# A change to a kernel

A Trainium2 kernel in Tile. Each change is traced through the code before it is run; then its result is given, and at the end why.

## The reference

~~~python
import numpy as np
import jax
import jax.numpy as jnp
def _softmax(x, axis=-1):
    return jax.nn.softmax(x, axis=axis)
def _gelu(x):
    return jax.nn.gelu(x, approximate=True)
def _silu(x):
    return jax.nn.silu(x)
def _sigmoid(x):
    return jax.nn.sigmoid(x)
def _layernorm(x, axis=-1, eps=1e-05):
    m = jnp.mean(x, axis=axis, keepdims=True)
    v = jnp.var(x, axis=axis, keepdims=True)
    return (x - m) / jnp.sqrt(v + eps)
def _scatter_add(tgt, idx, src, axis=0):
    return tgt.at[idx].add(src)
def _segment_sum(src, seg, n):
    return jax.ops.segment_sum(src, seg, n)
kernel_name = 'mk_prb_d1_jaxref_r8_73d949'
def setup_inputs(seed: int=0):
    np.random.seed(seed)
    _w = jnp.asarray
    def _L0_attn_setup():
        import jax, jax.numpy as jnp
        import numpy as np
        from math import sqrt
        ROPE_BASE = 6000.0
        def _rope_tables(seq_len, rope_dim, dtype):
            inv_freq = 1.0 / ROPE_BASE ** (jnp.arange(0, rope_dim, 2, dtype=jnp.float32) / rope_dim)
            t = jnp.arange(seq_len, dtype=jnp.float32)
            freqs = jnp.outer(t, inv_freq)
            emb = jnp.concatenate([freqs, freqs], axis=-1)
            return (jnp.cos(emb).astype(dtype), jnp.sin(emb).astype(dtype))
        def _rotate_half(x):
            x1, x2 = jnp.split(x, 2, axis=-1)
            return jnp.concatenate([-x2, x1], axis=-1)
        key = jax.random.key(seed)
        k1, k2, k3 = jax.random.split(key, 3)
        B, S, D = (2, 256, 128)
        H, DK = (16, 64)
        x = jax.random.normal(k1, (B, S, D), dtype=jnp.float32)
        W_qkv = jax.random.normal(k2, (3, H, DK, D), dtype=jnp.float32) * 0.02
        W_o = jax.random.normal(k3, (D, H * DK), dtype=jnp.float32) * 0.02
        return {'x': x, 'W_qkv': W_qkv, 'W_o': W_o}
    _L0_attn_in = _L0_attn_setup()
    def _L0_ffn_setup():
        import jax, jax.numpy as jnp
        import numpy as np
        TOP_K = 2
        key = jax.random.key(seed)
        ks = jax.random.split(key, 5)
        B, T, D, F, E = (2, 256, 128, 512, 8)
        x = jax.random.normal(ks[0], (B, T, D), dtype=jnp.float32)
        router_w = jax.random.normal(ks[1], (D, E + 1), dtype=jnp.float32) * 0.02
        router_b = jax.random.normal(ks[2], (E + 1,), dtype=jnp.float32) * 0.02
        w1 = jax.random.normal(ks[3], (E, D, F), dtype=jnp.float32) * 0.02
        w2 = jax.random.normal(ks[4], (E, F, D), dtype=jnp.float32) * 0.02
        return {'x': x, 'router_w': router_w, 'router_b': router_b, 'w1': w1, 'w2': w2}
    _L0_ffn_in = _L0_ffn_setup()
    _d = {'L0_attn_x': _L0_attn_in['x'], 'L0_attn_W_qkv': _L0_attn_in['W_qkv'], 'L0_attn_W_o': _L0_attn_in['W_o'], 'L0_ffn_router_w': _L0_ffn_in['router_w'], 'L0_ffn_router_b': _L0_ffn_in['router_b'], 'L0_ffn_w1': _L0_ffn_in['w1'], 'L0_ffn_w2': _L0_ffn_in['w2']}
    _x0 = _d['L0_attn_x']
    _d['L0_attn_x'] = jax.random.normal(jax.random.fold_in(jax.random.key(seed), 1), (32, 256, 128), dtype=_x0.dtype)
    del _x0
    return _d
def reference(L0_attn_x, L0_attn_W_qkv, L0_attn_W_o, L0_ffn_router_w, L0_ffn_router_b, L0_ffn_w1, L0_ffn_w2):
    def _L0_attn_ref(x, W_qkv, W_o):
        import jax, jax.numpy as jnp
        import numpy as np
        from math import sqrt
        ROPE_BASE = 6000.0
        def _rope_tables(seq_len, rope_dim, dtype):
            inv_freq = 1.0 / ROPE_BASE ** (jnp.arange(0, rope_dim, 2, dtype=jnp.float32) / rope_dim)
            t = jnp.arange(seq_len, dtype=jnp.float32)
            freqs = jnp.outer(t, inv_freq)
            emb = jnp.concatenate([freqs, freqs], axis=-1)
            return (jnp.cos(emb).astype(dtype), jnp.sin(emb).astype(dtype))
        def _rotate_half(x):
            x1, x2 = jnp.split(x, 2, axis=-1)
            return jnp.concatenate([-x2, x1], axis=-1)
        B, S, D = x.shape
        _, H, DK, _ = W_qkv.shape
        rope_dim = DK // 2
        qkv = jnp.einsum('bsm,qhdm->bqhsd', x, W_qkv)
        cos, sin = _rope_tables(S, rope_dim, x.dtype)
        qk = qkv[:, :2, :, :, :rope_dim]
        qk_rot = qk * cos + _rotate_half(qk) * sin
        qkv = qkv.at[:, :2, :, :, :rope_dim].set(qk_rot)
        Q, K, V = (qkv[:, 0], qkv[:, 1], qkv[:, 2])
        scores = jnp.einsum('bhqd,bhkd->bhqk', Q, K)
        causal = jnp.triu(jnp.ones((S, S), dtype=bool), k=1)
        scores = jnp.where(causal, -jnp.inf, scores) / sqrt(DK)
        attn = jax.nn.softmax(scores, axis=-1)
        out = jnp.einsum('bhqk,bhkd->bhqd', attn, V)
        out = out.transpose(0, 2, 1, 3).reshape(B, S, H * DK)
        return jnp.einsum('bsh,dh->bsd', out, W_o)
    def _L0_ffn_ref(x, router_w, router_b, w1, w2):
        import jax, jax.numpy as jnp
        import numpy as np
        TOP_K = 2
        E = w1.shape[0]
        logits = x @ router_w + router_b
        probs = jax.nn.softmax(logits, axis=-1)
        top_v, top_i = jax.lax.top_k(probs, TOP_K)
        gates = jnp.sum(jax.nn.one_hot(top_i, E + 1, dtype=x.dtype) * top_v[..., None], axis=-2)
        h = jax.nn.gelu(jnp.einsum('btd,edf->ebtf', x, w1), approximate=False)
        y = jnp.einsum('ebtf,efd->ebtd', h, w2)
        out = jnp.einsum('bte,ebtd->btd', gates[..., :E], y) + gates[..., E:] * x
        return out
    x = L0_attn_x
    xn = _layernorm(x, axis=-1)
    x = x + _L0_attn_ref(xn, L0_attn_W_qkv, L0_attn_W_o) + _L0_ffn_ref(xn, L0_ffn_router_w, L0_ffn_router_b, L0_ffn_w1, L0_ffn_w2)
    return x
_drawn_inputs = setup_inputs
def setup_inputs(seed=0):
    import zlib
    import numpy as np
    out = dict(_drawn_inputs(seed))
    spreads = {}
    factors = {'L0_ffn_router_b': 4.64,
     'L0_ffn_w1': 5.693,
     'L0_ffn_w2': 5.602,
     'L0_attn_W_qkv': 2.808,
     'L0_attn_W_o': 2.831}
    for name, (base, spread) in spreads.items():
        noise = np.random.default_rng([zlib.crc32(name.encode()), seed]).standard_normal(out[name].shape)
        drawn = base * np.exp(spread * noise) if base else spread * noise
        out[name] = jnp.asarray(drawn.astype(out[name].dtype))
    for name, factor in factors.items():
        out[name] = (out[name] * factor).astype(out[name].dtype)
    return out
~~~

## The kernel

This version passes the check below.

~~~python
import math
from contextlib import ExitStack
import numpy as np
import concourse.bass as bass
import concourse.tile as tile
from concourse import mybir
from concourse.masks import make_identity
from concourse._compat import with_exitstack
F32 = mybir.dt.float32
F32R = mybir.dt.float32r
BF16 = mybir.dt.bfloat16
I32 = mybir.dt.int32
U32 = mybir.dt.uint32
AF = mybir.ActivationFunctionType
ALU = mybir.AluOpType
AX = mybir.AxisListType
PSUM = bass.MemoryType.PSUM
DRAM = bass.MemoryType.DRAM
P = 128
SEQ = 256
D = 128
H = 16
DK = 64
FF = 512
E = 8
E1 = 9
GT = 512
BLK = 512
BIG = 1.0e30
ROPE_BASE = 6000.0
def n_blocks(ntok):
    return 2 * ntok // BLK + E
@with_exitstack
def tile_attention_moe(
    ctx: ExitStack,
    tc: tile.TileContext,
    x: bass.AP,
    wqk: bass.AP,
    wv: bass.AP,
    wo: bass.AP,
    rw: bass.AP,
    rb: bass.AP,
    w1: bass.AP,
    w2: bass.AP,
    rope: bass.AP,
    mask: bass.AP,
    tri: bass.AP,
    iota: bass.AP,
    out: bass.AP,
):
    nc = tc.nc
    NB_, S_, D_ = x.shape
    NTOK = NB_ * S_
    NT = NTOK // P
    NG = NTOK // GT
    NBLK = n_blocks(NTOK)
    NSLOT = NBLK * BLK
    NJ = NTOK // BLK
    xf = x.rearrange("b s d -> (b s) d")
    of = out.rearrange("b s d -> (b s) d")
    def grp(ap, g):
        return ap[g * GT : (g + 1) * GT, :].rearrange("(n p) d -> p n d", p=P)
    dram = ctx.enter_context(tc.tile_pool(name="dram", bufs=1, space=DRAM))
    dr3 = ctx.enter_context(tc.tile_pool(name="dr3", bufs=3, space=DRAM))
    cp = ctx.enter_context(tc.tile_pool(name="cp", bufs=1))
    p1 = ctx.enter_context(tc.tile_pool(name="p1", bufs=1))
    p2 = ctx.enter_context(tc.tile_pool(name="p2", bufs=2))
    p3 = ctx.enter_context(tc.tile_pool(name="p3", bufs=3))
    p4 = ctx.enter_context(tc.tile_pool(name="p4", bufs=4))
    p6 = ctx.enter_context(tc.tile_pool(name="p6", bufs=6))
    psA = ctx.enter_context(tc.tile_pool(name="psA", bufs=2, space=PSUM))
    psS = ctx.enter_context(tc.tile_pool(name="psS", bufs=2, space=PSUM))
    psT = ctx.enter_context(tc.tile_pool(name="psT", bufs=2, space=PSUM))
    psO = ctx.enter_context(tc.tile_pool(name="psO", bufs=1, space=PSUM))
    psY = ctx.enter_context(tc.tile_pool(name="psY", bufs=1, space=PSUM))
    xnd = dram.tile([NTOK, D], F32, name="xnd")
    xnt = dram.tile([NG, P, 2, GT], F32, name="xnt")
    accd = dram.tile([NTOK, D], F32, name="accd")
    xg = dram.tile([NSLOT + NTOK, D], F32, name="xg")
    wsc = dram.tile([E * P, 4 * FF], F32, name="wsc")
    eps = cp.tile([P, 1], F32, name="eps")
    nc.vector.memset(eps, 1e-5)
    warm = cp.tile([P, 1], F32, name="warm")
    nc.scalar.activation(warm, eps, AF.Sqrt)
    ident = cp.tile([P, P], F32, name="ident")
    make_identity(nc, ident)
    rope_sb = cp.tile([P, 2, SEQ], F32, name="rope_sb")
    mask_sb = cp.tile([P, 384], F32, name="mask_sb")
    cosb = rope_sb[:, 0:1, :].to_broadcast([P, 2, SEQ])
    sinb = rope_sb[:, 1:2, :].to_broadcast([P, 2, SEQ])
    def split(hi, lo, src):
        nc.scalar.copy(hi, src)
        nc.vector.tensor_tensor(out=lo, in0=src, in1=hi.bitcast(F32), op=ALU.subtract)
    def mm3(ps, ah, al, bh, bl, first=True, last=True):
        nc.tensor.matmul(ps, ah, bh, start=first, stop=False)
        nc.tensor.matmul(ps, ah, bl, start=False, stop=False)
        nc.tensor.matmul(ps, al, bh, start=False, stop=last)
    NQK = 2 * 2 * 4 * P
    wqk_h = cp.tile([P, NQK], F32R, name="wqk_h")
    wqk_l = cp.tile([P, NQK], F32R, name="wqk_l")
    wv_h = cp.tile([P, H * DK], F32R, name="wv_h")
    wv_l = cp.tile([P, H * DK], F32R, name="wv_l")
    wo_h = cp.tile([P, 8, P], F32R, name="wo_h")
    wo_l = cp.tile([P, 8, P], F32R, name="wo_l")
    rw_hl = cp.tile([P, 2, 16], F32R, name="rw_hl")
    def load_split(hi, lo, src):
        n = src.shape[1]
        t = p2.tile([P, 1024], F32, tag="wt", name="wtmp")
        nc.sync.dma_start(t[:, :n], src)
        for c in range(0, n, 512):
            d = slice(c, min(n, c + 512))
            split(hi[:, d], lo[:, d], t[:, d])
    def wqk_half(hq):
        c = slice(hq * 1024, (hq + 1) * 1024)
        load_split(wqk_h[:, c], wqk_l[:, c], wqk[:, c])
    rwt = cp.tile([P, 16], F32, name="rwt")
    rbb = cp.tile([P, E1], F32, name="rbb")
    def weights_rest():
        nc.vector.memset(rwt, 0.0)
        nc.sync.dma_start(rwt[:, :E1], rw)
        split(rw_hl[:, 0], rw_hl[:, 1], rwt)
        nc.sync.dma_start(rbb, rb.partition_broadcast(P))
        load_split(wo_h.rearrange("p a b -> p (a b)"), wo_l.rearrange("p a b -> p (a b)"), wo)
    tri_sb = cp.tile([P, P], BF16, name="tri_sb")
    ones_sb = cp.tile([P, P], BF16, name="ones_sb")
    NIO = iota.shape[1]
    iota_sb = cp.tile([P, NIO], F32, name="iota_sb")
    def route_constants():
        trit = p2.tile([P, P], F32, tag="trit", name="trit", bufs=1)
        nc.sync.dma_start(trit, tri)
        nc.vector.tensor_copy(tri_sb, trit)
        nc.vector.memset(ones_sb, 1.0)
        nc.sync.dma_start(iota_sb, iota)
    io_e = iota_sb[:, 0:E1]
    io_blk = iota_sb[:, 16 : 16 + NBLK]
    io_thr = iota_sb[:, 16 + NBLK : 16 + NBLK + NJ]
    io_p = iota_sb[:, NIO - 1 : NIO]
    io_tri = iota_sb[:, NIO - 65 : NIO - 1]
    rstd = cp.tile([P, NT], F32, name="rstd")
    mv = cp.tile([P, NT, 2], F32, name="mv")
    def load_x(g):
        xt = p3.tile([P, 4, D], F32, tag="xt", name="xt")
        nc.sync.dma_start(xt, grp(xf, g))
        return xt
    def moments(g, xt, i0, i1):
        bs = [p4.tile([P, 6], F32, tag="bs", name="bs") for _ in range(i0, i1)]
        for i in range(i0, i1):
            nc.vector.bn_stats(out=bs[i - i0], in_=xt[:, i, :])
        for i in range(i0, i1):
            nc.vector.bn_aggr(out=mv[:, g * 4 + i, :], in_=bs[i - i0])
    def spread(g0, g1):
        sl = slice(g0 * 4, g1 * 4)
        nc.scalar.activation(rstd[:, sl], mv[:, sl, 1], AF.Sqrt, bias=eps)
        nc.vector.reciprocal(rstd[:, sl], rstd[:, sl])
    lg = cp.tile([P, NT, E1], F32, name="lg")
    FIRST, MIDDLE, TURN, LAST = range(4)
    later = {}
    now = [0]
    def after(n, point, f):
        later.setdefault((now[0] + n, point), []).append(f)
    def run(point):
        q = later.pop((now[0], point), [])
        if point == TURN and len(q) > 1:
            later.setdefault((now[0] + 1, point), [])[:0] = q[1:]
            q = q[:1]
        for f in q:
            f()
    def norm(g, xt, xn, i0, i1):
        for i in range(i0, i1):
            t = g * 4 + i
            nc.vector.tensor_scalar(
                out=xn[:, i, :], in0=xt[:, i, :], scalar1=mv[:, t, 0:1], scalar2=rstd[:, t : t + 1],
                op0=ALU.subtract, op1=ALU.mult,
            )
        if i1 == 4:
            nc.sync.dma_start(grp(xnd, g), xn)
    def new_xn():
        return p2.tile([P, 4, D], F32, tag="xn", name="xn")
    def turn_x(xn):
        ps = psA.tile([P, GT], F32, tag="psA", name="ps_xt")
        for i in range(4):
            nc.tensor.transpose(ps[:, i * P : (i + 1) * P], xn[:, i, :], ident)
        return ps
    def keep_x(g, ps):
        hl = p2.tile([P, 2, GT], F32R, tag="xhl", name="xhl")
        split(hl[:, 0, :], hl[:, 1, :], ps)
        nc.sync.dma_start(xnt[g], hl.bitcast(F32))
        return hl
    def logits(hl):
        pl = psA.tile([P, 4, 128], F32, tag="psA", name="ps_lg")
        for i in range(4):
            t = slice(i * P, (i + 1) * P)
            nc.tensor.matmul(pl[:, i, 0:32], hl[:, 0, t], rw_hl.rearrange("p a b -> p (a b)"), start=True, stop=False)
            nc.tensor.matmul(pl[:, i, 0:16], hl[:, 1, t], rw_hl[:, 0], start=False, stop=True)
        return pl
    def keep_logits(g, pl):
        dst = lg[:, g * 4 : g * 4 + 4, :]
        nc.vector.tensor_tensor(out=dst, in0=pl[:, :, 0:E1], in1=rbb.unsqueeze(1).to_broadcast([P, 4, E1]), op=ALU.add)
        nc.vector.tensor_tensor(out=dst, in0=pl[:, :, 16 : 16 + E1], in1=dst, op=ALU.add)
    rope_engine = [nc.gpsimd]
    def proj_steps(g, hq, ready=None):
        st = {}
        def load():
            hl = ready
            if hl is None:
                hl = p2.tile([P, 2, GT], F32R, tag="xhl2", name="xhl2")
                nc.sync.dma_start(hl.bitcast(F32), xnt[g])
            st["hl"] = hl
            st["dq"] = dr3.tile([8, DK, 2, GT], F32, tag="dq", name="dq")
            st["r1"] = p2.tile([P, 2, GT], F32, tag="r1", name="r1")
            st["r2"] = p2.tile([P, 2, GT], F32, tag="r2", name="r2")
            st["n"] = p1.tile([P, 2, 2, GT], F32, tag="nn", name="nn")
            st["qk"] = []
            st["v"] = p2.tile([P, 4, 8 * DK], F32, tag="v", name="v")
        def wcols(q, k):
            c = ((hq * 2 + q) * 4 + k) * P
            return wqk_h[:, c : c + P], wqk_l[:, c : c + P]
        def rot(q, k):
            hl = st["hl"]
            wh, wl = wcols(q, k)
            ps = psA.tile([P, 2, SEQ], F32, tag="psA", name="ps_x")
            mm3(ps, wh, wl, hl[:, 0, :], hl[:, 1, :])
            a = p2.tile([P, 2, SEQ], F32, tag=f"ma{k}", name="ma", bufs=1)
            b = p2.tile([P, 2, SEQ], F32, tag=f"mb{k}", name="mb", bufs=1)
            nc.vector.tensor_tensor(out=a, in0=ps, in1=cosb, op=ALU.mult)
            nc.vector.tensor_tensor(out=b, in0=ps, in1=sinb, op=ALU.mult)
            st["x", k] = (a, b)
            if k == 0:
                return
            (x1c, x1s), (x2c, x2s) = st["x", 0], st["x", 1]
            v = lambda t: t[:, q, :].rearrange("p (a b) -> p a b", a=2)
            eng = rope_engine[0]
            eng.tensor_tensor(out=v(st["r1"]), in0=x1c, in1=x2s, op=ALU.subtract)
            eng.tensor_tensor(out=v(st["r2"]), in0=x2c, in1=x1s, op=ALU.add)
            if q == 1:
                dv = st["dq"].rearrange("h r a b -> h r (a b)")
                f = lambda t: t.rearrange("p a b -> p (a b)")
                nc.sync.dma_start(dv[:, 0:16, :], f(st["r1"]))
                nc.sync.dma_start(dv[:, 16:32, :], f(st["r2"]))
        def keep(k):
            hl = st["hl"]
            for q in range(2):
                wh, wl = wcols(q, 2 + k)
                ps = psA.tile([P, GT], F32, tag="psA", name="ps_n")
                mm3(ps, wh, wl, hl[:, 0, :], hl[:, 1, :])
                nc.scalar.copy(st["n"][:, k, q, :], ps)
            dv = st["dq"].rearrange("h r a b -> h r (a b)")
            nc.sync.dma_start(dv[4 * k : 4 * k + 4, 32:64, :], st["n"][:, k].rearrange("p a b -> p (a b)"))
            src = st["dq"].rearrange("(j w) r a b -> (w r) j a b", w=2)
            for j in (2 * k, 2 * k + 1):
                qk = p6.tile([P, 2, GT], F32, tag="qk", name="qk")
                nc.sync.dma_start(qk, src[:, j])
                st["qk"].append(qk)
        def val(i):
            hl = st["hl"]
            ps = psA.tile([P, 8 * DK], F32, tag="psA", name="ps_v")
            c = slice(hq * 8 * DK, (hq + 1) * 8 * DK)
            t = slice(i * P, (i + 1) * P)
            mm3(ps, hl[:, 0, t], hl[:, 1, t], wv_h[:, c], wv_l[:, c])
            nc.scalar.copy(st["v"][:, i, :], ps)
        steps = [
            lambda: (load(), rot(0, 0)), lambda: rot(0, 1), lambda: (rot(1, 0), val(0)), lambda: (rot(1, 1), val(1)),
            lambda: keep(0), lambda: keep(1), lambda: val(2), lambda: val(3),
        ]
        st["parts"] = load, rot, keep, val
        return st, steps
    G_MIX = 11 * NG // 16
    mixed = {}
    ysum = {}
    class Step:
        pass
    def scores(p):
        qk, t0 = p.st["qk"][p.j], p.b * SEQ
        s = [psS.tile([P, 384], F32, tag="psS", name="ps_s") for _ in range(2)]
        for c in range(2):
            for w in range(2):
                r = slice(w * DK, (w + 1) * DK)
                o = s[w][:, 0:P] if c == 0 else s[w][:, P:384]
                nc.tensor.matmul(
                    o, qk[r, 0, t0 + c * P : t0 + (c + 1) * P], qk[r, 1, t0 : t0 + (c + 1) * P],
                    start=True, stop=True,
                )
        p.s = s
        p.nm = p4.tile([P, 4], F32, tag="nm", name="nm")
        p.sm = p4.tile([P, 4], F32, tag="sm", name="sm")
        p.pr = [p6.tile([P, 384], F32, tag="pr", name="pr") for _ in range(2)]
    COLS = (slice(0, P), slice(P, 384))
    def exps(p, c):
        q = COLS[c]
        for w in range(2):
            k = slice(2 * w + c, 2 * w + c + 1)
            s = p.s[w][:, q]
            nc.vector.tensor_tensor_reduce(
                out=s, in0=s, in1=mask_sb[:, q], scale=-0.125, scalar=3.0e38,
                op0=ALU.add, op1=ALU.min, accum_out=p.nm[:, k],
            )
            nc.scalar.activation(p.pr[w][:, q], s, AF.Exp, bias=p.nm[:, k], scale=-1.0, accum_out=p.sm[:, k])
    def normalise(p, w):
        if w == 0:
            p.rs = p4.tile([P, 4], F32, tag="rs", name="rs")
            nc.vector.reciprocal(p.rs, p.sm)
        for c in range(2):
            e = p.pr[w][:, COLS[c]]
            k = slice(2 * w + c, 2 * w + c + 1)
            nc.vector.tensor_scalar(out=e, in0=e, scalar1=p.rs[:, k], scalar2=None, op0=ALU.mult)
    def flip(p):
        p.pt = []
        for w in range(2):
            pt = psT.tile([P, 384], F32, tag="psT", name="ps_t")
            for c in range(3):
                nc.tensor.transpose(pt[:, c * P : (c + 1) * P], p.pr[w][:, c * P : (c + 1) * P], ident)
            p.pt.append(pt)
    def keep_flip(p):
        p.et = []
        for w in range(2):
            et = p4.tile([P, 384], F32, tag="et", name="et")
            nc.scalar.copy(et, p.pt[w])
            p.et.append(et)
    def mix_in(p):
        st, j, b, t0 = p.st, p.j, p.b, p.b * SEQ
        if b == 0:
            st["o"] = psO.tile([P, GT], F32, tag="psO", name="ps_o")
        p.po = po = st["o"]
        v = st["v"]
        for c in range(2):
            for w in range(2):
                et = p.et[w]
                oo = po[w * DK : (w + 1) * DK, t0 : t0 + SEQ]
                hc = (2 * j + w) * DK
                if c == 0:
                    nc.tensor.matmul(oo, v[:, 2 * b, hc : hc + DK], et[:, 0:SEQ], start=True, stop=False)
                else:
                    nc.tensor.matmul(oo[:, P:], v[:, 2 * b + 1, hc : hc + DK], et[:, SEQ:], start=False, stop=True)
    def keep_high(p):
        p.oh = p2.tile([P, GT], F32R, tag="oh", name="oh")
        nc.scalar.copy(p.oh, p.po)
    def keep_low(p):
        p.ol = p2.tile([P, GT], F32R, tag="ol", name="ol")
        nc.vector.tensor_tensor(out=p.ol, in0=p.po, in1=p.oh.bitcast(F32), op=ALU.subtract)
        after(1, MIDDLE, lambda: project(p.g, p.hq * 4 + p.j, p.oh, p.ol))
    def project(g, c, oh, ol):
        if c == 0:
            ysum[g] = psY.tile([P, GT], F32, tag="psY", name="ps_y")
        mm3(ysum[g], wo_h[:, c, :], wo_l[:, c, :], oh, ol, first=c == 0, last=c == 7)
        if c == 7:
            after(1, FIRST, lambda: keep_y(g))
    def keep_y(g):
        ys = p2.tile([P, GT], F32, tag="ys", name="ys")
        nc.scalar.copy(ys, ysum.pop(g))
        xt = mixed.pop(g) if g >= G_MIX else load_x(g)
        after(1, TURN, lambda: finish(g, ys, xt))
    def finish(g, ys, xt):
        ps = psA.tile([P, 4, P], F32, tag="psA", name="ps_at")
        for i in range(4):
            nc.tensor.transpose(ps[:, i, :], ys[:, i * P : (i + 1) * P], ident)
        def done():
            nc.vector.tensor_tensor(out=xt, in0=xt, in1=ps, op=ALU.add)
            nc.sync.dma_start(grp(of if g >= G_MIX else accd, g), xt)
        after(1, FIRST, done)
    gate = cp.tile([P, NT, 2], F32, name="gate")
    slot = cp.tile([P, 2, NT], I32, name="slot")
    bidx = cp.tile([P, NBLK], I32, name="bidx")
    zero = cp.tile([P, D], F32, name="zero")
    def zero_step(i):
        def f():
            if i == 0:
                nc.vector.memset(zero, 0.0)
            ins = nc.sync.dma_start(
                xg[i * 8 * P : (i + 1) * 8 * P, :].rearrange("(n p) d -> p n d", p=P),
                zero.unsqueeze(1).to_broadcast([P, 8, D]),
            )
            tc.keep_in_program_order(ins)
        return f
    def expert_steps(e):
        st = {}
        def load():
            st["t"] = p2.tile([P, 2, FF], F32, tag="wt", name="ewt")
            nc.sync.dma_start(st["t"][:, 0, :], w1[e])
            nc.sync.dma_start(st["t"][:, 1, :], w2[e])
            st["hl"] = p2.tile([P, 2, 2, FF], F32R, tag="wt", name="ehl")
            after(2, LAST, lambda: half(0))
            after(3, LAST, lambda: half(1))
        def half(i):
            hl = st["hl"]
            nc.scalar.copy(hl[:, 0, i], st["t"][:, i])
            nc.gpsimd.tensor_tensor(
                out=hl[:, 1, i], in0=st["t"][:, i], in1=hl[:, 0, i].bitcast(F32), op=ALU.subtract
            )
            if i == 1:
                nc.sync.dma_start(wsc[e * P : (e + 1) * P, :], hl.bitcast(F32).rearrange("p a b c -> p (a b c)"))
        return [load, None, None]
    rt = {}
    def route_softmax(g0, g1):
        n = (g1 - g0) * 4
        sl = slice(g0 * 4, g1 * 4)
        B3 = [P, n, E1]
        lv = lg[:, sl, :]
        r = p2.tile([P, NT], F32, tag="r_a", name="r_a")
        nc.vector.tensor_reduce(out=r[:, :n], in_=lv, axis=AX.X, op=ALU.max)
        nc.vector.tensor_tensor(out=lv, in0=lv, in1=r[:, :n].unsqueeze(2).to_broadcast(B3), op=ALU.subtract)
        nc.scalar.activation(lv, lv, AF.Exp)
        def second():
            q = p2.tile([P, NT], F32, tag="r_a", name="r_b")
            nc.vector.tensor_reduce(out=q[:, :n], in_=lv, axis=AX.X, op=ALU.add)
            nc.vector.reciprocal(q[:, :n], q[:, :n])
            nc.vector.tensor_tensor(out=lv, in0=lv, in1=q[:, :n].unsqueeze(2).to_broadcast(B3), op=ALU.mult)
        after(1, LAST, second)
    tix = cp.tile([P, 2, NT], F32, name="tix")
    def route_top(g):
        tv = p2.tile([P, 4, 8], F32, tag="r_tv", name="r_tv")
        ti = p2.tile([P, 4, 8], U32, tag="r_ti", name="r_ti")
        for i in range(4):
            pv = lg[:, g * 4 + i, :]
            nc.vector.max(out=tv[:, i, :], in_=pv)
            nc.vector.max_index(out=ti[:, i, :], in_max=tv[:, i, :], in_values=pv)
        sl = slice(g * 4, g * 4 + 4)
        nc.vector.tensor_copy(gate[:, sl, :], tv[:, :, 0:2])
        nc.vector.tensor_copy(tix[:, :, sl], ti[:, :, 0:2].rearrange("p a b -> p b a"))
    def route_steps():
        B3 = [P, NT, E1]
        n3 = NT * E1
        ns = {}
        def view(k, i):
            return ns["big"][k][:, i * n3 : (i + 1) * n3].rearrange("p (a b) -> p a b", b=E1)
        def s0():
            ns["big"] = [p2.tile([P, 4 * FF], F32, tag="wt", name="r_big") for _ in range(2)]
            ns["oh"] = oh = [view(0, 1), view(0, 2)]
            for c in range(2):
                nc.vector.tensor_tensor(
                    out=oh[c], in0=tix[:, c, :].unsqueeze(2).to_broadcast(B3),
                    in1=io_e.unsqueeze(1).to_broadcast(B3), op=ALU.is_equal,
                )
        def s1():
            oh = ns["oh"]
            ns["m"] = p1.tile(B3, BF16, tag="r_m", name="r_m")
            nc.vector.tensor_tensor(out=ns["m"], in0=oh[0], in1=oh[1], op=ALU.add)
        HT = min(32, NT)
        def count(dst, lhs):
            def f():
                for a in range(0, NT, HT):
                    ps = psA.tile([P, HT, E1], F32, tag="psA", name="ps_r")
                    nc.tensor.matmul(ps, lhs, ns["m"][:, a : a + HT, :], start=True, stop=True)
                    nc.vector.tensor_copy(view(*dst)[:, a : a + HT, :], ps)
            return f
        def scan(k, i):
            def f():
                cur = ns.get("cur", view(0, 0))
                nxt = view(1, 1 + i)
                nc.vector.tensor_copy(nxt[:, 0:k, :], cur[:, 0:k, :])
                nc.vector.tensor_tensor(out=nxt[:, k:, :], in0=cur[:, k:, :], in1=cur[:, : NT - k, :], op=ALU.add)
                ns["cur"] = nxt
            return f
        def s2():
            pre, cur, tot = view(1, 0), ns["cur"], view(0, 0)
            nc.vector.tensor_tensor(out=pre, in0=pre, in1=cur, op=ALU.add)
            nc.vector.tensor_tensor(out=pre, in0=pre, in1=tot, op=ALU.subtract)
        def s3():
            cnt = ns["cur"][:, NT - 1, 0:E]
            cmp_ = p1.tile([P, E, NJ], F32, tag="r_cmp", name="r_cmp")
            nc.vector.tensor_tensor(
                out=cmp_, in0=cnt.unsqueeze(2).to_broadcast([P, E, NJ]),
                in1=io_thr.unsqueeze(1).to_broadcast([P, E, NJ]), op=ALU.is_gt,
            )
            nb = p1.tile([P, E], F32, tag="r_nb", name="r_nb")
            nc.vector.tensor_reduce(out=nb, in_=cmp_, axis=AX.X, op=ALU.add)
            c2 = p1.tile([P, E, E], F32, tag="r_c2", name="r_c2")
            nc.vector.tensor_tensor(
                out=c2, in0=nb.unsqueeze(1).to_broadcast([P, E, E]),
                in1=io_tri.rearrange("p (a b) -> p a b", a=E), op=ALU.mult,
            )
            beg = p1.tile([P, E], F32, tag="r_beg", name="r_beg")
            end = p1.tile([P, E], F32, tag="r_end", name="r_end")
            nc.vector.tensor_reduce(out=beg, in_=c2, axis=AX.X, op=ALU.add)
            nc.vector.tensor_tensor(out=end, in0=beg, in1=nb, op=ALU.add)
            base = p1.tile([P, E1], F32, tag="r_base", name="r_base")
            nc.vector.memset(base, float(NSLOT))
            nc.vector.tensor_scalar(out=base[:, 0:E], in0=beg, scalar1=float(BLK), scalar2=None, op0=ALU.mult)
            ns["base"], ns["end"] = base, end
        def s4():
            pre = view(1, 0)
            nc.vector.tensor_tensor(out=pre, in0=pre, in1=ns["base"].unsqueeze(1).to_broadcast(B3), op=ALU.add)
        def s5(c):
            def f():
                oh = ns["oh"][c]
                t0 = p2.tile([P, NT], F32, tag="r_a", name="r_t0")
                nc.vector.tensor_tensor(out=oh, in0=oh, in1=view(1, 0), op=ALU.mult)
                nc.vector.tensor_reduce(out=t0, in_=oh, axis=AX.X, op=ALU.add)
                nc.vector.tensor_copy(slot[:, c, :], t0)
            return f
        def s6():
            be = ns["big"][0][:, 3 * n3 : 3 * n3 + NBLK * E].rearrange("p (a b) -> p a b", b=E)
            nc.vector.tensor_tensor(
                out=be, in0=io_blk.unsqueeze(2).to_broadcast([P, NBLK, E]),
                in1=ns["end"].unsqueeze(1).to_broadcast([P, NBLK, E]), op=ALU.is_ge,
            )
            ej = p1.tile([P, NBLK], F32, tag="r_ej", name="r_ej")
            nc.vector.tensor_reduce(out=ej, in_=be, axis=AX.X, op=ALU.add)
            nc.vector.tensor_scalar(out=ej, in0=ej, scalar1=float(E - 1), scalar2=float(P), op0=ALU.min, op1=ALU.mult)
            nc.vector.tensor_scalar(out=ej, in0=ej, scalar1=io_p, scalar2=None, op0=ALU.add)
            nc.vector.tensor_copy(bidx, ej)
        out_ = [s0, s1, count((1, 0), tri_sb), count((0, 0), ones_sb)]
        k, i = 1, 0
        while k < NT:
            out_.append(scan(k, i))
            k, i = 2 * k, 1 - i
        return out_ + [s2, s3, s4, s5(0), s5(1), s6]
    scattered = []
    row_dep = mybir.DependencyInfo(mybir.DependencyClass.Sync, mybir.DependencyReason.DATA)
    def scatter_steps(g):
        box = {}
        def load():
            box["xn"] = p2.tile([P, 4, D], F32, tag=("xb", "hg")[g % 2], name="xn_g")
            tc.keep_in_program_order(nc.gpsimd.dma_start(box["xn"], grp(xnd, g)))
        def one(i):
            t = g * 4 + i
            for c in range(2):
                ins = nc.gpsimd.indirect_dma_start(
                    out=xg[:, :], out_offset=bass.IndirectOffsetOnAxis(ap=slot[:, c, t : t + 1], axis=0),
                    in_=box["xn"][:, i, :], in_offset=None,
                )
                tc.declare_no_dep(ins.ins, group="scatter", reason="every row of xg is written once")
                tc.add_to_no_dep_group("scatter", ins.ins)
                scattered.append(ins.ins.name)
                tc.keep_in_program_order(ins)
        return load, [lambda i=i: one(i) for i in range(4)]
    def moe():
        wts, xbs, hls, hhs, pys = {}, {}, {}, {}, {}
        def fetch(j):
            wt = p2.tile([P, 2, 2, FF], F32R, tag=("wt", "wt", "v")[j % 3], name="wt")
            wts[j] = wt
            nc.gpsimd.indirect_dma_start(
                out=wt.bitcast(F32).rearrange("p a b c -> p (a b c)"), out_offset=None, in_=wsc[:, :],
                in_offset=bass.IndirectOffsetOnAxis(ap=bidx[:, j : j + 1], axis=0),
            )
        def fetch_x(j):
            xb = p2.tile([P, 4, D], F32, tag="xb", name="xb")
            eng = nc.gpsimd if j < 2 else nc.sync
            ins = eng.dma_start(xb, xg[j * BLK : (j + 1) * BLK, :].rearrange("(n p) d -> p n d", p=P))
            if j < 2:
                tc.keep_in_program_order(ins)
            xbs[j] = xb
            for name in scattered:
                tc.add_manual_dep(ins.ins, name, row_dep, reason="rows of every scatter")
        def turn(j):
            xb = xbs.pop(j)
            ps = psT.tile([P, BLK], F32, tag="psT", name="ps_xb")
            for i in range(4):
                nc.tensor.transpose(ps[:, i * P : (i + 1) * P], xb[:, i, :], ident)
            hl = p2.tile([P, 2, BLK], F32R, tag="xhl", name="xbl")
            split(hl[:, 0], hl[:, 1], ps)
            hls[j] = hl
        def front(j, f):
            wt, hl = wts[j], hls[j]
            fc = slice(f * P, (f + 1) * P)
            pool, tag = ((psA, "psA"), (psS, "psS"))[f % 2]
            ph = pool.tile([P, BLK], F32, tag=tag, name="ps_h")
            mm3(ph, wt[:, 0, 0, fc], wt[:, 1, 0, fc], hl[:, 0, :], hl[:, 1, :])
            hg = p2.tile([P, BLK], F32, tag="hg", name="hg")
            nc.scalar.activation(hg, ph, AF.Gelu)
            hh = p6.tile([P, 2, BLK], F32R, tag="qk", name="hh")
            nc.vector.tensor_copy(hh[:, 0], hg)
            nc.vector.tensor_tensor(out=hh[:, 1], in0=hg, in1=hh[:, 0].bitcast(F32), op=ALU.subtract)
            hhs[j, f] = hh
        def back(j, f):
            wt, hh = wts[j], hhs.pop((j, f))
            fc = slice(f * P, (f + 1) * P)
            if f == 0:
                pool, tag = ((psO, "psO"), (psY, "psY"))[j % 2]
                pys[j] = pool.tile([P, BLK], F32, tag=tag, name="ps_my")
            mm3(pys[j], wt[:, 0, 1, fc], wt[:, 1, 1, fc], hh[:, 0], hh[:, 1], first=f == 0, last=f == 3)
            if f == 3:
                ys = p2.tile([P, BLK], F32, tag="ys", name="mys")
                nc.scalar.copy(ys, pys.pop(j))
                pys[j] = ys
        def store(j):
            ys = pys.pop(j)
            pt = psT.tile([P, 4, P], F32, tag="psT", name="ps_yt")
            for i in range(4):
                nc.tensor.transpose(pt[:, i, :], ys[:, i * P : (i + 1) * P], ident)
            yt = p2.tile([P, 4, D], F32, tag="oh", name="yt")
            nc.scalar.copy(yt, pt)
            nc.sync.dma_start(xg[j * BLK : (j + 1) * BLK, :].rearrange("(n p) d -> p n d", p=P), yt)
        LAG = 3
        last = 4 * NBLK + LAG + 3
        def start():
            fetch(0)
            fetch(1)
            fetch_x(0)
            fetch_x(1)
        def step(i):
            if i == 0:
                turn(0)
            if i == 1:
                fetch(2)
            j, f = divmod(i, 4)
            if j < NBLK:
                if f == 1 and j + 2 < NBLK:
                    fetch_x(j + 2)
                if f == 1 and j + 1 < NBLK:
                    turn(j + 1)
                front(j, f)
            k = i - LAG
            if 0 <= k < 4 * NBLK:
                back(*divmod(k, 4))
                if k % 4 == 3 and k // 4 + 3 < NBLK:
                    fetch(k // 4 + 3)
            k -= 2
            if k >= 0 and k % 4 == 3:
                store(k // 4)
        return start, [lambda i=i: step(i) for i in range(last)]
    def combine_steps(g):
        box = {}
        def one(i):
            if i == 0:
                box["ac"] = p3.tile([P, 4, D], F32, tag="xt", name="xt")
                nc.sync.dma_start(box["ac"], grp(xf if g >= G_MIX else accd, g))
            if i % 2 == 0:
                box[i // 2] = p2.tile([P, 2, 2, D], F32, tag=("xb", "hg")[i // 2], name="yy")
            t = g * 4 + i
            for c in range(2):
                ins = nc.gpsimd.indirect_dma_start(
                    out=box[i // 2][:, i % 2, c, :], out_offset=None, in_=xg[:, :],
                    in_offset=bass.IndirectOffsetOnAxis(ap=slot[:, c, t : t + 1], axis=0),
                )
        def add(i):
            ac, yy = box["ac"], box[i // 2]
            t = g * 4 + i
            for c in range(2):
                ins = nc.vector.scalar_tensor_tensor(
                    out=ac[:, i, :], in0=yy[:, i % 2, c, :], scalar=gate[:, t, c : c + 1], in1=ac[:, i, :],
                    op0=ALU.mult, op1=ALU.add,
                )
                tc.keep_in_program_order(ins)
            if i == 3 and g >= G_MIX:
                mixed[g] = ac
            elif i == 3:
                nc.sync.dma_start(grp(of, g), ac)
        return [lambda i=i: one(i) for i in range(4)], [lambda i=i: add(i) for i in range(4)]
    AHEAD = 5
    LATEK = 1
    PLACE = 1
    units = [(g, hq) for g in range(NG) for hq in range(2)]
    sts, todo = {}, []
    with tc.manual_schedule(engines={mybir.EngineType.PE}):
        x0 = load_x(0)
        moments(0, x0, 0, 4)
        spread(0, 1)
        wqk_half(0)
        nc.sync.dma_start(rope_sb, rope)
        xn0 = new_xn()
        norm(0, x0, xn0, 0, 4)
        hl0 = keep_x(0, turn_x(xn0))
        sts[0], steps = proj_steps(*units[0], ready=hl0)
        load, rot, keep, val = sts[0]["parts"]
        load()
        rot(0, 0)
        rot(0, 1)
        load_split(wv_h, wv_l, wv)
        rot(1, 0)
        rot(1, 1)
        keep(0)
        keep(1)
        wqk_half(1)
        val(0)
        val(1)
        val(2)
        val(3)
        nc.sync.dma_start(mask_sb, mask)
        sts[1], todo = proj_steps(*units[1], ready=hl0)
        weights_rest()
        keep_logits(0, logits(hl0))
        for f in todo[:AHEAD]:
            f()
        todo = todo[AHEAD:]
        for g in (1, 2):
            moments(g, load_x(g), 0, 4)
        spread(1, 3)
    ctx.enter_context(
        tc.manual_schedule(engines={mybir.EngineType.PE, mybir.EngineType.Activation})
    )
    flow = []
    for u, (g, hq) in enumerate(units):
        for j in range(4):
            for b in range(2):
                p = Step()
                p.u, p.g, p.hq, p.j, p.b = u, g, hq, j, b
                flow.append(p)
    NF = len(flow)
    MID = G_MIX * 16
    flow[MID:MID] = [None] * 3
    def moments_flow(g):
        xt = load_x(g)
        after(2, LAST, lambda: moments(g, xt, 0, 2))
        after(3, LAST, lambda: moments(g, xt, 2, 4))
    def norm_flow(g):
        xt, xn = load_x(g), new_xn()
        def turn():
            ps = turn_x(xn)
            after(1, FIRST, lambda: keep(ps))
        def keep(ps):
            hl = keep_x(g, ps)
            after(1, TURN, lambda: route(hl))
        def route(hl):
            pl = logits(hl)
            after(1, FIRST, lambda: keep_logits(g, pl))
        after(2, LAST, lambda: norm(g, xt, xn, 0, 2))
        after(3, LAST, lambda: norm(g, xt, xn, 2, 4))
        after(4, TURN, turn)
    def at(i):
        return flow[i] if 0 <= i < len(flow) else None
    def tick(i):
        p0, p1_, p2_, p3_ = at(i), at(i - 1), at(i - 2), at(i - 3)
        pair = p3_ is not None and p3_.b == 1
        run(FIRST)
        if pair:
            keep_high(p3_)
        if p2_:
            keep_flip(p2_)
        if p1_:
            normalise(p1_, 0)
        if p0:
            p0.st = sts[p0.u]
            scores(p0)
        if pair:
            keep_low(p3_)
        if p0:
            exps(p0, 0)
        if p1_:
            normalise(p1_, 1)
        if p0:
            exps(p0, 1)
        run(MIDDLE)
        if todo:
            todo.pop(0)()
        if p2_:
            mix_in(p2_)
        if p1_:
            flip(p1_)
        run(TURN)
        run(LAST)
    early = []
    bounds = [1, 3, 6, 10, NG]
    for a, b in zip(bounds, bounds[1:]):
        if a > 1:
            for g in range(a, b):
                early += [lambda g=g: moments_flow(g), None]
            early += [None, None, None]
            early.append(lambda a=a, b=b: spread(a, b))
        for g in range(a, b):
            early += [lambda g=g: norm_flow(g), None]
    early += [None] * 6 + [lambda: route_softmax(0, NG // 2), None, lambda: route_softmax(NG // 2, NG), None, None]
    tops = [lambda g=g: route_top(g) for g in range(NG)]
    early += tops + route_steps()
    rows, loads = [], []
    for g in range(NG):
        load, ones = scatter_steps(g)
        loads.append(load)
        rows += ones
    nrow = 0
    side = sum([expert_steps(e) for e in range(E)], []) + [route_constants] + [zero_step(i) for i in range((NSLOT + NTOK) // P // 8)]
    late, addq = [], []
    order = list(range(G_MIX))
    for n, g in enumerate(range(G_MIX, NG)):
        order.insert(PLACE + 3 * n, g)
    for g in order:
        fetches, adds = combine_steps(g)
        late += fetches
        addq += adds
    nlate, nadd = 0, 0
    LAGC = 5
    RATE = 1
    ROPE = 8
    HEAD, TAIL = (0, 0, 2), 6
    SIDE0 = 20
    i = 0
    while i < len(flow) + 3 or later:
        now[0] = i
        if i == MID:
            while nrow < len(rows):
                if nrow % 4 == 3 and loads:
                    loads.pop(0)()
                rows[nrow]()
                nrow += 1
            start, steps = moe()
            start()
        if i == MID + 3:
            while later:
                for point in range(4):
                    run(point)
                steps.pop(0)()
                now[0] += 1
            now[0] = i
            while len(steps) > TAIL:
                steps.pop(0)()
        m = i if i < MID else max(MID, i - 3)
        u, k = divmod(m, 8)
        if i == MID + 3 + ROPE:
            rope_engine[0] = nc.gpsimd
        if k == 0 and 0 < u < len(units) - 1 and not MID <= i < MID + 3:
            sts[u + 1], todo = proj_steps(*units[u + 1])
        tick(i)
        if MID <= i < MID + 3:
            for _ in range(HEAD[i - MID]):
                steps.pop(0)()
        elif i >= MID + 3:
            while steps:
                steps.pop(0)()
        if i < MID and side and i >= SIDE0 and (i % 2 == 0 or i % 4 == 1):
            f = side.pop(0)
            if f:
                f()
        if i < MID:
            if early:
                f = early.pop(0)
                if f:
                    f()
                if not early:
                    rope_engine[0] = nc.vector
                    assert not side
                    for f in loads[:3]:
                        f()
                    loads = loads[3:]
            elif k >= 2:
                for _ in range(RATE):
                    if nrow < len(rows):
                        if nrow % 4 == 3 and loads:
                            loads.pop(0)()
                        rows[nrow]()
                        nrow += 1
        elif i >= MID + 3:
            if k >= LATEK and nlate < len(late):
                late[nlate]()
                nlate += 1
            if nadd < nlate and (nlate - nadd > LAGC or nlate == len(late)):
                addq[nadd]()
                nadd += 1
        i += 1
    while nadd < len(addq):
        if nlate < len(late):
            late[nlate]()
            nlate += 1
        addq[nadd]()
        nadd += 1
_INS = ["x", "wqk", "wv", "wo", "rw", "rb", "w1", "w2", "rope", "mask", "tri", "iota"]
def constants(ntok):
    inv = (1.0 / np.float32(ROPE_BASE) ** (np.arange(0, 32, 2, dtype=np.float32) / np.float32(32))).astype(np.float32)
    ang = np.outer(np.arange(SEQ, dtype=np.float32), inv).astype(np.float32)
    rope = np.stack([np.cos(ang), np.sin(ang)]).astype(np.float32)
    rope = np.ascontiguousarray(np.tile(rope.transpose(2, 0, 1), (8, 1, 1)))
    dm = np.triu(np.full((P, P), -BIG, np.float32), 1)
    mask = np.concatenate([dm, np.zeros((P, P), np.float32), dm], axis=1)
    tri = np.triu(np.ones((P, P), np.float32), 1)
    nblk, nj = n_blocks(ntok), ntok // BLK
    row = np.zeros(16 + nblk + nj + 65, np.float32)
    row[:E1] = np.arange(E1)
    row[16 : 16 + nblk] = np.arange(nblk)
    row[16 + nblk : 16 + nblk + nj] = np.arange(nj) * BLK
    row[16 + nblk + nj : -1] = np.tril(np.ones((E, E), np.float32), -1).ravel()
    iota = np.tile(row, (P, 1)).astype(np.float32)
    iota[:, -1] = np.arange(P)
    return {"rope": rope, "mask": mask, "tri": tri, "iota": iota}
def layout(L0_attn_x, L0_attn_W_qkv, L0_attn_W_o, L0_ffn_router_w, L0_ffn_router_b, L0_ffn_w1, L0_ffn_w2):
    w = np.asarray(L0_attn_W_qkv)
    qk = w[:2].reshape(2, 2, 8, DK, D)
    parts = [qk[:, :, :, 0:16], qk[:, :, :, 16:32], qk[:, :, 0:4, 32:64], qk[:, :, 4:8, 32:64]]
    qk = np.stack([p.reshape(2, 2, P, D) for p in parts], axis=2)
    wqk = qk.transpose(1, 0, 2, 3, 4).reshape(2 * 2 * 4 * P, D).T
    wv = w[2].reshape(H * DK, D).T
    wo = np.asarray(L0_attn_W_o).T.reshape(8, P, D).transpose(1, 0, 2).reshape(P, 8 * D)
    w2 = np.asarray(L0_ffn_w2).reshape(E, 4, P, D).transpose(0, 2, 1, 3).reshape(E, P, 4 * D)
    d = {
        "x": L0_attn_x, "wqk": wqk, "wv": wv, "wo": wo, "rw": L0_ffn_router_w, "rb": L0_ffn_router_b,
        "w1": L0_ffn_w1, "w2": w2,
    }
    d = {k: np.ascontiguousarray(v) for k, v in d.items()}
    d.update(constants(L0_attn_x.shape[0] * L0_attn_x.shape[1]))
    return d
def kernel(**inputs):
    import concourse.bacc as bacc
    from concourse.bass_utils import run_bass_kernel_spmd
    data = layout(**inputs)
    nc = bacc.Bacc("TRN2", target_bir_lowering=False, num_devices=1)
    arrays, args = {}, []
    for name in _INS:
        a = data[name]
        arrays[f"in_{name}"] = a
        args.append(nc.dram_tensor(f"in_{name}", a.shape, mybir.dt.from_np(a.dtype), kind="ExternalInput").ap())
    shape = data["x"].shape
    args.append(nc.dram_tensor("out_0", shape, F32, kind="ExternalOutput").ap())
    with tile.TileContext(nc) as tc:
        tile_attention_moe(tc, *args)
    r = run_bass_kernel_spmd(nc, [arrays], core_ids=[0])
    return r.results[0]["out_0"]
~~~

## The check

Each version is built for the chip and then run in the instruction-level simulator with its race detector on. The run must end, and the outputs must be finite and agree with the reference within bounds. A version can fail by a data race, a semaphore race, a deadlock, NaN or inf, wrong values, a read of memory that it has not written, or a refusal by the build. The simulator fills memory that was never written with NaN and refuses most reads of bytes that still belong to an earlier tile. Tile gives a tile its slot at its first write; tiles of one tag take their slots in the order in which the code first writes them, while other ready work may be reordered; a deadlock over slots is found when the kernel is built.

## Change 1, to the kernel above

~~~diff
--- before.py
+++ after.py
@@ -636,7 +636,7 @@
             elif i == 3:
                 nc.sync.dma_start(grp(of, g), ac)
         return [lambda i=i: one(i) for i in range(4)], [lambda i=i: add(i) for i in range(4)]
-    AHEAD = 5
+    AHEAD = 3
     LATEK = 1
     PLACE = 1
     units = [(g, hq) for g in range(NG) for hq in range(2)]
@@ -655,16 +655,16 @@
         load()
         rot(0, 0)
         rot(0, 1)
+        rot(1, 0)
+        keep(0)
+        rot(1, 1)
+        keep(1)
         load_split(wv_h, wv_l, wv)
-        rot(1, 0)
-        rot(1, 1)
-        keep(0)
-        keep(1)
-        wqk_half(1)
         val(0)
         val(1)
         val(2)
         val(3)
+        wqk_half(1)
         nc.sync.dma_start(mask_sb, mask)
         sts[1], todo = proj_steps(*units[1], ready=hl0)
         weights_rest()
~~~

### Trace

1. The diff, in order.
   - `AHEAD` goes from 5 to 3. This sets how many of unit 1's eight steps run in the prologue, and touches tags `qk`, `nn`, `v`, `xhl` and `todo`.
   - In unit 0's prologue the order becomes `rot(1, 0)`, `keep(0)`, `rot(1, 1)`, `keep(1)`, then `load_split(wv_h, ...)`. This touches tags `psA`, `ma*`, `mb*`, `r1`, `r2`, `nn`, `qk` and the DRAM tile `dq`.
   - `wqk_half(1)` moves behind `val(3)`. This touches tag `wt` and columns 1024:2048 of `wqk_h`/`wqk_l`.

2. `AHEAD = 3`. The prologue runs `(load(), rot(0, 0))`, `rot(0, 1)` and `(rot(1, 0), val(0))`. Five steps remain: rot(1,1) with val(1), keep(0), keep(1), val(2), val(3). `todo.pop(0)()` takes one per tick, at ticks 0 to 4. `todo` is replaced at i = 8 (`k == 0 and 0 < u`), by when it is empty. `p0.st = sts[p0.u]` first needs unit 1 at tick 8, so the values are there.

3. Is `hl0` held too long in tag `xhl` (2 slots)? Its last reader is val(3) at tick 4. `norm_flow(1)` runs at i = 0, turns at 4 and keeps at 5, taking slot two. `norm_flow(2)` runs at i = 2, turns at 6 and keeps at 7, and needs `hl0`'s slot. The reader at tick 4 is earlier in PE order, so no cycle forms.

4. Tag `qk` has 6 slots. Unit 0 takes 4, and unit 1's keep(0) at tick 1 takes 2. keep(1) at tick 2 needs j = 0 and j = 1 of unit 0, whose last scores are at ticks 1 and 3. Those scores do not depend on keep(1)'s loads. In the old order keep(1) ran at tick 0 and waited longer for the same slots.

5. Weights. `wcols(q, k)` with hq = 0 reaches at most column ((0+1)*4+3)*128+128 = 1024, covered by `wqk_half(0)`. Unit 1 reads 1024:2048 only after `wqk_half(1)`, which still precedes `todo[:AHEAD]`. `wv_h` and `wv_l` are written before `val(0)`. All weight reads have earlier writers.

6. Now the moved `keep(0)`. It reads DRAM tile `dq`, shape [8, 64, 2, 512], through `src = st["dq"].rearrange("(j w) r a b -> (w r) j a b", w=2)` and `nc.sync.dma_start(qk, src[:, j])` for j = 0, 1. That is heads 0 to 3 with all 64 rows each. Who writes those rows before this point?
   - Rows 32:64 of heads 0:4 come from `dv[4 * k : 4 * k + 4, 32:64, :]` inside the same `keep(0)`, ahead of the loads.
   - Rows 0:16 and 16:32 come only from `dv[:, 0:16, :]` and `dv[:, 16:32, :]` under `if q == 1`, beyond `if k == 0: return`.

7. Hand run. `rot(0,0)` returns at k == 0. `rot(0,1)` fills `r1`/`r2` at q = 0 and issues no DMA. `rot(1,0)` returns early. Then `keep(0)` issues its two `qk` loads. Only `rot(1,1)`, traced after it, stores `r1` and `r2`. Rows 0:32 of heads 0 to 3 therefore have no earlier writer, and dependencies follow the traced accesses. The store from `rot(1,1)` becomes a write after that read, ordered behind the loads instead of ahead of them.

8. Could `dq` already hold something useful? This is the first `dq` of the kernel, and nothing has written these rows of it, so they are unwritten memory, filled with NaN. The load covers partitions 0:32 and 64:96 of each `qk` tile from those bytes, all 2×512 columns. `scores` reads those `qk` tiles from tick 0 on.

9. `keep(1)` comes after `rot(1,1)`, so heads 4 to 7 are complete. Unit 1 keeps the step order rot(1,1) before keep(0), so the fault is confined to unit 0's first two pairs. PSUM traffic in the new order only rotates through `psA`'s two slots with the same readers.

10. Weighing. Slots, weights and step counts hold. The certain fault is the `dq` read in unit 0's `keep(0)`: half its rows are never written beforehand, on any schedule, since the later write is ordered after it. A failure by NaN comes second. The forecast is a failure by a read of unwritten memory.

Verdict before the run: it reads memory that it has not written, or goes out of bounds (chance of passing: 3 in 100).

### Result

The version produced NaN or inf.

~~~text
NonfiniteError: dq_168 has 65536 nan elements, 50%
~~~

## Trying a fix

Steps 6 and 7 found it. `dq_168` is unit 0's `dq`; the counts fit one load of `src[:, j]`: 128×2×512 = 131072 elements, half of them, 65536, unwritten. The repair must trace `rot(1, 1)` before `keep(0)`; unit 1's steps already have that order.

~~~diff
--- before.py
+++ after.py
@@ -657,6 +657,6 @@
         rot(0, 1)
         rot(1, 0)
+        rot(1, 1)
         keep(0)
-        rot(1, 1)
         keep(1)
         load_split(wv_h, wv_l, wv)
~~~

With `rot(1, 1)` first, the stores of `r1` and `r2` fill rows 0:32 of all eight heads before either load of `keep(0)`, which then wait for them. No tile or count changes, and the later weight loads and `AHEAD = 3` stay. The remaining risk is a slot deadlock, over `qk` or `xhl`, that the NaN hid, since five steps of unit 1 now fall in ticks 0 to 4; the printed order shows no cycle there, so a pass is likely. Chance of passing: 91 in 100.

The patched version passed the check.

The run confirms that the fault is cured; the patched version was not run on a chip. The NaN could not have hidden a slot deadlock, as the try feared: such a deadlock is found when the kernel is built, and the failing version had been built and was running when its NaN was reported. The patch traces the whole of `keep(0)` behind `rot(1, 1)`, its matmuls and its store of rows 32:64 included, though only its loads need that order. It gives up the early `keep(0)`, the faulty part of the change; the later `load_split(wv_h, wv_l, wv)` and `wqk_half(1)` stay, as does `AHEAD = 3`. No run tested these remaining hunks one at a time.

## Why change 1 failed

In straight code such as this, with no manual dependency between the two, a load of DRAM scratch can wait for a store only where the store is traced earlier; this follows from the code's program order and from dependencies that follow the traced accesses. Before the change, `rot(1, 1)` stood above `keep(0)` and protected it. A chip would meet the fault too (not run): by the code, the rotary rows would load whatever DRAM held, so unit 0's Q and K of heads 0 to 3 would be wrong.

The trace in hindsight. The cause was reached. Steps 6 and 7 decided it, and they hold.

Step 10 is false in its forecast of "a failure by a read of unwritten memory", which named the right mechanism but the wrong kind of failure. No separate refusal for unwritten memory was printed: the check reported NaN in `dq` itself, and the result is listed as NaN or inf.

The failing run bears out step 8's unwritten memory holding the fill. Since that version was built before it ran, its build had already found no slot deadlock over `xhl` or `qk`, as steps 3 and 4 expected; the patched version keeps `AHEAD = 3` and passed. No second fault showed.

To carry over. When calls that share a DRAM scratch tile are reordered, list for each load every row range it covers and the call that stores it, including stores guarded by a condition such as `if q == 1`, and see that each store is traced before the load. In a simulator that fills unwritten memory with NaN, such a read may be reported as NaN in the scratch tile itself.
